# A change to a kernel

A Trainium2 kernel in raw Bass. Each change is traced through the code before it is run; then its result is given, and at the end why.

## The inputs

From the reference program:

~~~python
kernel_name = 'mk_seq_preln_d4_jaxref_r8_d91d40'
~~~

The reference program's inputs, by name, type and shape:

~~~text
L0_attn_x: float32 [4, 512, 128]
L0_attn_w_qkv: float32 [384, 128]
L0_attn_w_o: float32 [128, 128]
L0_ffn_q_node_w: float32 [15, 128]
L0_ffn_q_node_b: float32 [15]
L0_ffn_q_w1: float32 [16, 128, 64]
L0_ffn_q_b1: float32 [16, 64]
L0_ffn_q_w2: float32 [16, 64, 128]
L0_ffn_q_b2: float32 [16, 128]
L0_ffn_k_node_w: float32 [15, 128]
L0_ffn_k_node_b: float32 [15]
L0_ffn_k_w1: float32 [16, 128, 64]
L0_ffn_k_b1: float32 [16, 64]
L0_ffn_k_w2: float32 [16, 64, 128]
L0_ffn_k_b2: float32 [16, 128]
L0_ffn_v_node_w: float32 [15, 128]
L0_ffn_v_node_b: float32 [15]
L0_ffn_v_w1: float32 [16, 128, 64]
L0_ffn_v_b1: float32 [16, 64]
L0_ffn_v_w2: float32 [16, 64, 128]
L0_ffn_v_b2: float32 [16, 128]
L1_attn_Wq: float32 [128, 128]
L1_attn_Wk: float32 [128, 128]
L1_attn_Wv: float32 [128, 128]
L1_attn_Wout: float32 [128, 128]
L1_attn_bout: float32 [128]
L1_ffn_router_w: float32 [128, 16]
L1_ffn_router_b: float32 [16]
L1_ffn_w_gate: float32 [16, 128, 176]
L1_ffn_w_up: float32 [16, 128, 176]
L1_ffn_w_down: float32 [16, 176, 128]
L1_ffn_sw_gate: float32 [128, 176]
L1_ffn_sw_up: float32 [128, 176]
L1_ffn_sw_down: float32 [176, 128]
L2_attn_in_proj_w: float32 [256, 128]
L2_attn_conv_w: float32 [128, 1, 4]
L2_attn_conv_b: float32 [128]
L2_attn_x_proj_w: float32 [33, 128]
L2_attn_dt_proj_w: float32 [128, 1]
L2_attn_dt_proj_b: float32 [128]
L2_attn_A_log: float32 [128, 16]
L2_attn_out_proj_w: float32 [128, 128]
L2_ffn_Wg: float32 [128, 8]
L2_ffn_W1: float32 [8, 128, 256]
L2_ffn_W2: float32 [8, 128, 256]
L2_ffn_W3: float32 [8, 256, 128]
L3_attn_W_in: float32 [128, 128]
L3_attn_b_in: float32 [128]
L3_attn_W_gx: float32 [128, 128]
L3_attn_b_gx: float32 [128]
L3_attn_W_ga: float32 [128, 128]
L3_attn_b_ga: float32 [128]
L3_attn_a_param: float32 [128]
L3_attn_W_out: float32 [128, 128]
L3_attn_b_out: float32 [128]
L3_ffn_weight: float32 [8, 128, 128]
L3_ffn_bias: float32 [8, 128]
L3_ffn_router_weight: float32 [8, 128]
L3_ffn_router_bias: float32 [8]
~~~

## The kernel

This version passes the check below. Parts that the changes do not touch are left out, as marked.

~~~python
from contextlib import ExitStack
import numpy as np
import concourse.bass as bass
from concourse import mybir
F32 = mybir.dt.float32
BF16 = mybir.dt.bfloat16
U32 = mybir.dt.uint32
ALU = mybir.AluOpType
ACT = mybir.ActivationFunctionType
AX = mybir.AxisListType
P = 128
D = 128
NB, S = 4, 512
# ... lines 14 to 35 left out
NSTATE, DCONV = 16, 4
# ... lines 37 to 39 left out
def shape_constants():
    bf = mybir.dt.np(BF16)
    eye = np.eye(P, dtype=np.float32)
    center = (eye - np.float32(1.0 / D)).astype(np.float32)
    mean = np.full((P, P), 1.0 / D, np.float32)
    ones = np.ones((P, P), np.float32)
# ... lines 46 to 69 left out
    before = np.triu(np.ones((P, P), np.float32), 1)
# ... lines 71 to 77 left out
def build(nc, a, out):
    with ExitStack() as ctx:
        held = {}
        ctx.enter_context(nc.allow_non_contiguous_dma(reason="a bias goes one element to a partition"))
        def sb(name, shape, dt=F32):
            return ctx.enter_context(nc.sbuf_tensor("sb_" + name, shape, dt))
        def sem(name):
            if name not in held:
                held[name] = ctx.enter_context(nc.semaphore(name))
            return held[name]
        psum = ctx.enter_context(nc.psum_tensor("psum", [P, 8, S], F32))
        x = sb("x", [P, NB, S])
        h = sb("h", [P, NB, S])
        eye, center, mean, ones = (sb(n, [P, P]) for n in ("eye", "center", "mean", "ones"))
        sumspread, before, iota = sb("sumspread", [P, P]), sb("before", [P, P], BF16), sb("iota", [P, 16])
# ... lines 93 to 99 left out
        eps = sb("eps", [P, 1])
        one = sb("one", [P, 1])
        WV0, WO0, WQ1, WK1, WV1, WO1, WX2, WZ2, WOUT2, WSSM, WROUT3, WNODE = range(12)
        wT = sb("wT", [P, 12, D])
        nodeT = wT[:, WNODE, :]
# ... lines 105 to 111 left out
        b2 = sb("b2", [P, 3, D])
        node_b = sb("node_b", [P, 1])
        woT = sb("woT", [P, GROUPS, D])
        bout1 = sb("bout1", [P, 1])
        router1, router1_row = sb("router1", [P, E1]), sb("router1_row", [P, E1])
        shared_gate_up = sb("shared_gate_up", [P, 2 * P])
        HI = 64
        shared_hi = sb("shared_hi", [P, HI + F1R])
        shared_down = sb("shared_down", [P, 2, D])
        gate_up, down_ = sb("gate_up", [P, 2, 2, 2 * F1]), sb("down", [P, 2, 2, 2, D])
# ... lines 122 to 128 stand in the diff
        dt_w, dt_b = sb("dt_w", [P, 1]), sb("dt_b", [P, 1])
        a_neg = sb("a_neg", [P, NSTATE])
        dt_rep = sb("dt_rep", [P, P])
        wg2 = sb("wg2", [P, E2])
        W_IN, W_GX, W_GA, W_OUT = range(4)
        w_3 = sb("w_3", [P, 4, D])
        b_3 = sb("b_3", [P, 4])
        a_par = sb("a_par", [P, 4])
        half_b = sb("half_b", [P, 2])
        w_e3 = sb("w_e3", [P, E3, D])
        bias3 = sb("bias3", [P, D])
# ... lines 140 to 146 left out
        squares = view(0, 2 * S).rearrange("p (r s) -> p r s", r=2)
        rstd = view(2 * S, NB * S).rearrange("p (b s) -> p b s", b=NB)
        squares_one, centered_one, rstd_one = (view(12800 + S * n, S) for n in range(3))
        wraw = view(4096, 12 * D).rearrange("p (n d) -> p n d", n=12)
        rows = view(8192, NB * TT * D).rearrange("p (t d) -> p t d", d=D)
        part_r, part_b = view(14336, S)[0:2 * NSTATE], view(14848, S // 2, BF16)[0:2 * NSTATE]
# ... lines 153 to 210 left out
        gathered = view(6208, 2 * NT * D).rearrange("p (t k d) -> p t k d", t=NT, k=K1)
# ... lines 212 to 217 left out
        hidT = view(0, 4 * P).rearrange("p (r f t) -> p r f t", r=2, f=2)
        y_rows = view(512, 2 * PT * D).rearrange("p (r t d) -> p r t d", r=2, t=PT)
        blank = view(10240, 10 * ROW)
        blank_rows = blank.rearrange("p (r d) -> p r d", r=10)
        def batches(at):
            return view(at, NB * S).rearrange("p (b s) -> p b s", b=NB)
# ... lines 224 to 234 stand in the diff
        st3 = spare_k[:, 6 * S:7 * S]
        weight2, weight_rem = (view(at, NT * E2).rearrange("p (t e) -> p t e", t=NT) for at in (5120, 5248))
        weight_parts = view(6208, NT * KSTACK // 2, BF16).rearrange("p (t n) -> p t n", t=NT)
        sel3 = batches(8192)
        RP = 4
        picked = ring(512, RP)
# ... lines 241 to 246 left out
        expert_out = nc.dram_tensor("expert_out", [K1 * NTOK, D], F32, kind="Internal").ap()
        x_ready, ln_done = sem("x_ready"), sem("ln_done")
# ... lines 249 to 259 left out
        ATTN0, FFN0, ATTN1, FFN1, ATTN2, FFN2, ATTN3, FFN3 = range(8)
# ... lines 261 to 264 left out
        def x_before(stage):
            return NB * (stage + 1)
        X_ORDER = ((FFN2, 0), (ATTN3, 0), (FFN2, 1), (ATTN3, 1), (FFN2, 2), (FFN2, 3), (ATTN3, 2), (ATTN3, 3))
        LN_ORDER = ((ATTN3, 0), (ATTN3, 1), (ATTN3, 2), (FFN3, 0), (FFN3, 1), (ATTN3, 3), (FFN3, 2), (FFN3, 3))
        def x_after(stage, b):
            return x_before(FFN2) + X_ORDER.index((stage, b)) + 1
        def norm_of(stage, b):
            return NB * ATTN3 + LN_ORDER.index((stage, b)) + 1
        PARTS3 = ((0, 1), (2,), (3,))
        def outs_before(stage):
# ... lines 275 to 281 stand in the diff
                for c in range(per):
                    for k, step in enumerate(steps):
                        if step is None:
                            continue
                        if c >= k:
# ... lines 287 to 299 left out
        def _(sp):
            sp.dma_start(eye[:], a["c_eye"]).then_inc(sem("input_loaded"), 16)
            xr = a["L0_attn_x"].rearrange("b (t p) d -> p (b t) d", p=P)
            sp.dma_start(rows, xr).then_inc(sem("input_loaded"), 16)
            for t, n in ((center, "c_center"), (mean, "c_mean"), (ones, "c_ones")):
                sp.dma_start(t[:], a[n]).then_inc(sem("ln_consts"), 16)
            sp.wait_ge(sem("cleared"), 3)
            square = {WV0: a["L0_attn_w_qkv"][2 * D:3 * D, :], WO0: a["L0_attn_w_o"], WQ1: a["L1_attn_Wq"], WK1: a["L1_attn_Wk"],
                      WV1: a["L1_attn_Wv"], WO1: a["L1_attn_Wout"], WX2: a["L2_attn_in_proj_w"][0:D, :],
                      WZ2: a["L2_attn_in_proj_w"][D:2 * D, :], WOUT2: a["L2_attn_out_proj_w"], WSSM: a["L2_attn_x_proj_w"],
                      WROUT3: a["L3_ffn_router_weight"]}
            for n, src in square.items():
# ... lines 312 to 348 left out
            for n in range(4):
                sp.dma_start(result[n], blank[:, 0:8 * D]).then_inc(sem("result_cleared"), 16)
# ... lines 351 to 447 left out
            for n in range(NB * E2):
# ... lines 449 to 455 left out
                sp.dma_start(spread2[:, n % SPREAD2, :], weight_rows2[b, e:e + 1, :].broadcast_to([P, S])).then_inc(spread2_loaded[n % SPREAD2][0], 16)
            for b in range(NB):
# ... lines 458 to 462 left out
                for k in range(2):
                    es = slice(k * E3 // 2, (k + 1) * E3 // 2)
                    sp.dma_start(picks3[:, b % 2, es, :], pick_rows3[b:b + 1, es, :].broadcast_to([P, E3 // 2, S])).then_inc(
# ... lines 466 to 472 left out
        def _(pool):
            clears = [(wraw, 0.0), (b2[:], 0.0), (node_b[:], 0.0), (eps[:], EPS), (one[:], 1.0), (woT[:], 0.0),
# ... lines 475 to 485 left out
            pool.memset(blank_rows[:, :, D], SKIP).then_inc(sem("blank_marked"), 1)
            pool.wait_ge(setup, SETUP.index("row_numbers") + 1)
            pool.wait_ge(sem("table_cleared"), 64)
            pool.wait_ge(sem("exp1"), NB * GROUPS * GTILES - GTILES // 2)
            for p, part in enumerate(PARTS1):
                for b in part:
                    ts = slice(b * TT, (b + 1) * TT)
                    pool.wait_ge(sem("h_rows_ready"), b + 1)
                    nc.gpsimd.tensor_copy(h_rows[1][:, ts, 0:D], h_rows[0][:, ts, 0:D]).then_inc(sem("rows_doubled"), 1)
                    if b < NB - 1:
                        nc.gpsimd.tensor_tensor(x[:, b, :], x[:, b, :], h[:, b, :], ALU.add).then_inc(sem("h_added"), 1)
                pool.wait_ge(sem("rows_doubled"), part[-1] + 1)
                pool.wait_ge(setup, SETUP.index(f"places1_{p}") + 1)
# ... lines 499 to 504 left out
            nc.gpsimd.tensor_tensor(x[:, NB - 1, :], x[:, NB - 1, :], h[:, NB - 1, :], ALU.add).then_inc(sem("h_added"), 1)
# ... lines 506 to 510 left out
                        out=expert_out, out_offset=bass.IndirectOffsetOnAxis(ap=row_at[:, q % 2, j:j + 1], axis=0),
                        in_=y_rows[:, q % 2, j, :], in_offset=None, bounds_check=K1 * NTOK - 1,
                        oob_is_err=False).then_inc(y_stored[q % 2], 16)
            def drive_states(b, begin):
                for n in range(NSTATE):
                    pool.wait_ge(sem("b_spread"), b * NSTATE + n + 1)
# ... lines 517 to 524 stand in the diff
                nc.gpsimd.tensor_copy(sel3[0:E3, b, :], chosen_rows[0:E3, b, :]).then_inc(sem("sel3_ready"), 1)
        @block.tensor
        def _(pe):
            def bank(n, m=S):
                return psum[:, n, 0:m]
            def mm(out_, w, r, start=True, stop=True, **kw):
                return nc.tensor.matmul(out_, w, r, start=start, stop=stop, **kw)
            def norm_steps(s, ring=NB):
                n = NB * s
                def subtract_mean(b):
                    pe.wait_ge(x_ready, n + b + 1)
                    mm(bank(b % ring), center[:], x[:, b, :]).then_inc(sem("ln_centered"), 1)
                def variance(b):
                    pe.wait_ge(sem("ln_squared"), n + b + 1)
                    if b >= 2:
                        pe.wait_ge(sem("ln_logged"), n + b - 1)
                    mm(bank(4 + b % 2), mean[:], squares[:, b % 2, :]).then_inc(sem("ln_var"), 1)
                return subtract_mean, variance
            def center_one(s, b, at):
                n = NB * s
                pe.wait_ge(x_ready, n + b + 1)
                if b >= 1:
                    pe.wait_ge(ln_done, n + b)
                mm(bank(at), center[:], x[:, b, :]).then_inc(sem("ln_centered"), 1)
            def variance_one(s, b, at):
                pe.wait_ge(sem("ln_squared"), NB * s + b + 1)
                mm(bank(at), mean[:], squares_one).then_inc(sem("ln_var"), 1)
            def layer_norm(s):
                subtract_mean, variance = norm_steps(s)
                if s == 0:
                    pe.wait_ge(sem("ln_consts"), 48)
                    pe.wait_ge(x_ready, NB)
                for b in range(NB + 1):
                    if b < NB:
                        subtract_mean(b)
                    if b >= 1:
                        if s == 0 and b == 1:
                            pe.wait_ge(sem("wT_ready"), 3)
                        variance(b - 1)
            def stage_norm(s):
                layer_norm(s)
                pe.wait_ge(ln_done, NB * s + NB)
# ... lines 567 to 579 left out
            mm(psum[:, 0, 0:NB], wT[:, WV0, :], token_sum[:]).then_inc(sem("attn0_mm"), 1)
            pe.wait_ge(sem("attn0_out"), 1)
            mm(psum[:, 1, 0:NB], wT[:, WO0, :], value_sum[:]).then_inc(sem("attn0_mm"), 1)
            def project_q(b, at=6):
                pe.wait_ge(ln_done, b + NB * ATTN1 + 1)
                mm(bank(at), wT[:, WQ1, :], h[:, b, :]).then_inc(sem("qkv1_done"), 1)
            def project_k(b, at=6):
                mm(bank(at), wT[:, WK1, :], h[:, b, :]).then_inc(sem("qkv1_done"), 1)
            def project_v(b, at=6):
                pe.wait_ge(sem("kparts_ready"), b + 1)
                mm(bank(at), wT[:, WV1, :], h[:, b, :]).then_inc(sem("qkv1_done"), 1)
# ... lines 591 to 595 left out
            def nodes(b):
                pe.wait_ge(ln_done, NB * FFN0 + b + 1)
# ... lines 598 to 652 left out
            def beside_trees(b, c):
# ... lines 654 to 662 left out
                else:
# ... lines 664 to 669 left out
                    if 1 <= c <= 4:
                        if c == 1:
                            pe.wait_ge(x_ready, x_before(FFN0) + b - 1)
                            if b >= 2:
                                pe.wait_ge(sem("ln_logged"), NB * ATTN1 + b - 1)
# ... lines 675 to 717 left out
            def turn_maxima(b, g):
                n = GROUPS * b + g
                pe.wait_ge(sem("maxparts_ready"), n + 1)
                for t in range(TT):
                    m = mm(psum[0:4 * PARTS, 6, t * P:(t + 1) * P], maxparts[:, g % 2, t].rearrange("p i j -> p (i j)"), eye_b[:],
                           skip_group_check=True)
# ... lines 724 to 779 left out
            def attend_batch(b, first, last):
# ... lines 781 to 804 left out
                def beside(g, kt):
# ... lines 806 to 812 left out
                            pe.wait_ge(sem("ln_logged"), NB * FFN1 + b - 1)
# ... lines 814 to 846 left out
                    elif (g, kt) == (3, 0) and not last:
                        if first:
                            pe.wait_ge(sem("sums_logged"), n - 1)
                        else:
                            pe.wait_ge(x_ready, x_before(ATTN1) + b)
# ... lines 852 to 877 left out
            pe.wait_ge(setup, SETUP.index("eye_b") + 1)
# ... lines 879 to 882 left out
            for t in range(TT):
# ... lines 884 to 889 left out
                if t == 1:
                    pe.wait_ge(sem("ln_logged"), NB * ATTN1 + tail)
# ... lines 892 to 913 left out
            pe.wait_ge(ln_done, NB * ATTN1 + NB)
# ... lines 915 to 934 left out
            pe.wait_ge(setup, SETUP.index("chosen1_1") + 1)
# ... lines 936 to 943 left out
            pe.wait_ge(setup, SETUP.index("places1_1") + 1)
            score1(2, 1)
            turn_h(NB - 1, 7)
            pe.wait_ge(setup, SETUP.index("logits1_2") + 1)
# ... lines 948 to 956 left out
            def score_tokens(w, n, at, row=None):
                if row is not None:
                    mm(psum[:, at, 0:NT * n].rearrange("p (t e) -> p t e", t=NT), ones[:],
                       row[:].unsqueeze(1).broadcast_to([P, NT, n]), True, False, skip_group_check=True)
                for t in range(NT):
                    m = mm(psum[:, at, t * n:(t + 1) * n], h[:, t // TT, t % TT * P:(t % TT + 1) * P], w,
                           t == 0 and row is None, t == NT - 1, skip_group_check=True)
# ... lines 964 to 969 left out
            def turn_in(u, c, n, begin):
# ... lines 971 to 975 left out
                nc.tensor.transpose(psum[:, c % 2, 0:P], x_in[:, r, c % PT, 0:D], eye[:]).then_inc(sem("x1_turned"), 1)
# ... lines 977 to 984 left out
            def turn_hidden(u, c, n, begin):
# ... lines 986 to 988 left out
                for k in range(2):
                    m = nc.tensor.transpose(psum[:, 4 + c % 2, k * P:(k + 1) * P], hid_rows[:, c % 2, k * P:(k + 1) * P], eye[:])
                m.then_inc(sem("hid1_turned"), 1)
            def down(u, c, n, begin):
# ... lines 993 to 995 left out
                for rows_, p, e in tile(c):
                    for k in range(2):
                        m = mm(psum[rows_, 6 + c % 2, 0:D], hidT[:, c % 2, k, rows_], down_[:, p, e, k, :], k == 0, k == 1,
                               tile_position=(0, rows_.start))
                m.then_inc(sem("y1_done"), 1)
# ... lines 1001 to 1046 stand in the diff
                b, n = divmod(i, NSTATE)
                if i >= 2:
                    pe.wait_ge(sem("b_spread"), i - 1)
                mm(bank(i % 2), pick[:, n, :], wparts[:, b, :]).then_inc(sem("b_done"), 1)
            def spread_c(i):
                b, n = divmod(i, NSTATE)
                if i >= RC:
                    pe.wait_ge(sem("read_ready"), i - RC + 1)
                mm(bank(2 + i % RC), pick[:, NSTATE + n, :], wparts[:, b, :]).then_inc(sem("c_done"), 1)
            def add_state(i):
                pe.wait_ge(sem("read_ready"), i + 1)
                mm(bank(6), eye[:], read[:, i % 2, :], i % NSTATE == 0, i % NSTATE == NSTATE - 1).then_inc(sem("y_added"), 1)
            def project_out(b):
                pe.wait_ge(sem("ygate_ready"), b + 1)
                mm(bank(7), wT[:, WOUT2, :], ygate[:]).then_inc(sem("batch_out"), 1)
# ... lines 1062 to 1065 left out
            for i in range(NSCAN):
# ... lines 1067 to 1070 left out
                if i % NSTATE == 0 and i >= NSTATE:
                    project_out(i // NSTATE - 1)
# ... lines 1073 to 1093 left out
            def down2(n):
# ... lines 1095 to 1099 left out
                if i == 0 and b >= 2:
                    pe.wait_ge(x_ready, x_after(ATTN3, b - 2))
                mm(bank(7 - b % 2), w3_2[:, e, k, :], hid2[:, n % HID2, :], i == 0, i == NC2 - 1).then_inc(sem("down2_done"), 1)
            def center3(b, at):
                pe.wait_ge(x_ready, x_after(FFN2, b))
                if b >= 1:
                    pe.wait_ge(ln_done, norm_of(ATTN3, b - 1))
                mm(bank(at), center[:], x[:, b, :]).then_inc(sem("ln_centered"), 1)
            def variance3(b, at):
                pe.wait_ge(sem("ln_squared"), norm_of(ATTN3, b))
                mm(bank(at), mean[:], squares3).then_inc(sem("ln_var"), 1)
            def project3(b, at):
                pe.wait_ge(ln_done, norm_of(ATTN3, b))
# ... lines 1113 to 1121 left out
            def center4(b, at):
                pe.wait_ge(x_ready, x_after(ATTN3, b))
                mm(bank(at), center[:], x[:, b, :]).then_inc(sem("ln_centered"), 1)
            def variance4(b, at):
                pe.wait_ge(sem("ln_squared"), norm_of(FFN3, b))
                mm(bank(at), mean[:], squares4[:, b % 2, :]).then_inc(sem("ln_var"), 1)
            def score4(part, at):
                pe.wait_ge(ln_done, norm_of(FFN3, part[-1]))
# ... lines 1130 to 1192 left out
            def turn_out(b):
                pe.wait_ge(x_ready, x_before(FFN3) + b + 1)
# ... lines 1195 to 1227 left out
        def _(act):
            def bank(n, m=S):
                return psum[:, n, 0:m]
            def f(out_, in_, func, **kw):
                return nc.scalar.activation(out_, in_, func, **kw)
            LOG_EXP = "natural_log_exp_and_others"
            def square(n, b, ring=NB):
                act.wait_ge(sem("ln_centered"), n + b + 1)
                if b >= 2:
                    act.wait_ge(sem("ln_var"), n + b - 1)
                f(squares[:, b % 2, :], bank(b % ring), ACT.Square).then_inc(sem("ln_squared"), 1)
            def deviation(n, b):
                act.wait_ge(sem("ln_var"), n + b + 1)
                f(rstd[:, b, :], bank(4 + b % 2), ACT.Ln, bias=eps[:]).then_inc(sem("ln_logged"), 1)
                act.wait_ge(sem("ln_logged"), n + b + 1)
                f(rstd[:, b, :], rstd[:, b, :], ACT.Exp, scale=-0.5).then_inc(sem("ln_rstd"), 1)
            def center_and_square_one(s, b, at):
                act.wait_ge(sem("ln_centered"), NB * s + b + 1)
                f(centered_one, bank(at), ACT.Copy)
                f(squares_one, bank(at), ACT.Square).then_inc(sem("ln_squared"), 1)
            def deviation_one(s, b, at):
                act.wait_ge(sem("ln_var"), NB * s + b + 1)
                f(rstd_one, bank(at), ACT.Ln, bias=eps[:]).then_inc(sem("ln_logged"), 1)
                act.wait_ge(sem("ln_logged"), NB * s + b + 1)
                f(rstd_one, rstd_one, ACT.Exp, scale=-0.5).then_inc(sem("ln_rstd"), 1)
# ... lines 1253 to 1289 left out
            def copy_turned(b, t, at):
                act.wait_ge(sem("probs_turned0"), b * TT + t + 1)
                f(probsT0[:, :, t * P:(t + 1) * P], bank(at).rearrange("p (k q) -> p k q", k=TT),
                  ACT.Copy).then_inc(sem("probsT0"), 1)
# ... lines 1294 to 1325 left out
            def copy_max_rows(b, g):
# ... lines 1327 to 1330 left out
                f(max_rows[0:4 * PARTS, g % 2, :], psum[0:4 * PARTS, 6, :], ACT.Copy).then_inc(sem("max_rows_ready"), 1)
            def copy_heads(b, g):
# ... lines 1333 to 1336 left out
                f(head_raw, bank(HEADS_BANK), ACT.Copy).then_inc(sem("head_raw_ready"), 1)
            def invert_sums(b, g):
# ... lines 1339 to 1342 left out
                f(inverse, bank(MISC_BANK), ACT.Ln).then_inc(sem("sums_logged"), 1)
                act.wait_ge(sem("sums_logged"), n + 1)
                f(inverse, inverse, ACT.Exp, scale=-1.0).then_inc(sem("inverse_ready"), 1)
            def exp_router(p):
                ts = tiles_of(PARTS1[p])
                act.wait_ge(setup, SETUP.index(f"logits1_{p}") + 1)
                f(prob_r[:, ts, :], prob_r[:, ts, :], ACT.Exp).then_inc(sem("act_setup"), 1)
            def copy_h_rows(b, at):
                act.wait_ge(sem("h_turned"), b + 1)
                f(h_rows[0][:, b * TT:(b + 1) * TT, 0:D], bank(at).rearrange("p (t d) -> p t d", t=TT), ACT.Copy).then_inc(sem("h_rows_ready"), 1)
            def route_beside(g, kt):
                if (g, kt) == (0, 2):
                    exp_router(0)
                if (g, kt) == (1, 2):
                    act.wait_ge(setup, SETUP.index("row_numbers") + 1)
# ... lines 1358 to 1368 left out
            def exp_batch(b, first, last):
                for g in range(GROUPS):
                    n = GROUPS * b + g
                    begin = first and g == 0
                    for kt in range(TT):
                        for j in range(4):
# ... lines 1375 to 1378 left out
                            f(expT[:, kt % 2, j, :], bank(2 + i % 2), ACT.Exp).then_inc(sem("exp1"), 1)
# ... lines 1380 to 1399 left out
            center_and_square_one(FFN1, NB - 1, 7)
            deviation_one(FFN1, NB - 1, 6)
            def shared_gates(b):
# ... lines 1403 to 1406 left out
                f(shared_act0, bank(lo), ACT.Silu).then_inc(sem("shared_gate"), 1)
                f(shared_act1[HI:HI + F1R], psum[0:F1R, hi, :], ACT.Silu).then_inc(sem("shared_gate"), 1)
            shared_gates(0)
            nc.scalar.preload_act_table_set(LOG_EXP)
# ... lines 1411 to 1414 left out
            def copy_in(u, c, n, begin):
# ... lines 1416 to 1418 left out
                f(xT_in[:, c % 2, :], psum[:, c % 2, 0:P], ACT.Copy).then_inc(sem("xT1_ready"), 1)
            def gate(u, c, n, begin):
# ... lines 1421 to 1423 left out
                f(gate_act[:, c % 2, :], psum[:, 2 + c % 2, 0:F1], ACT.Silu).then_inc(sem("gate1_ready"), 1)
            def copy_out(u, c, n, begin):
# ... lines 1426 to 1429 left out
                f(y_rows[:, r, c % PT, :], psum[:, 6 + c % 2, 0:D], ACT.Copy).then_inc(sem("y1_ready"), 1)
            run_tiles(act, (copy_in, gate, None, copy_out))
            act.wait_ge(sem("attn2_loaded"), 80)
            nc.scalar.preload_act_table_set(LOG_EXP)
            f(a_neg[:], a_neg[:], ACT.Exp).then_inc(sem("act_setup"), 1)
            act.wait_ge(setup, SETUP.index("a_neg") + 1)
# ... lines 1436 to 1468 stand in the diff
                act.wait_ge(sem("b_done"), i + 1)
                if i >= RB:
                    act.wait_ge(sem("drive_ready"), i - RB + 1)
# ... lines 1472 to 1477 stand in the diff
            for i in range(COPIES_AHEAD):
                take_b(i)
            for i in range(NSCAN):
# ... lines 1481 to 1486 stand in the diff
            act.wait_ge(sem("attn3_loaded"), 16 * 9)
            f(a_par[:, 1:2], a_par[:, 0:1], ACT.Abs).then_inc(sem("act_setup"), 1)
            act.wait_ge(sem("act_setup"), 6)
            f(a_par[:, 1:2], a_par[:, 1:2], ACT.Exp, scale=-1.0).then_inc(sem("act_setup"), 1)
            act.wait_ge(sem("act_setup"), 7)
            f(a_par[:, 1:2], a_par[:, 1:2], ACT.Ln, bias=one[:]).then_inc(sem("act_setup"), 1)
            SILU_TANH, SQRT = "silu_and_others", "sqrt_and_others"
            nc.scalar.preload_act_table_set(SILU_TANH)
            def copy_weights2(b):
                act.wait_ge(sem("weights_turned2"), b + 1)
                f(turned2[0:E2, b, :], psum[0:E2, 6, :], ACT.Copy).then_inc(sem("turned2_ready"), 1)
            def silu2(n):
# ... lines 1499 to 1501 left out
                f(gact2[:, n % UP2, :], bank(2 * (n % UP2)), ACT.Silu).then_inc(sem("gact2_ready"), 1)
            def copy_and_square3(b, at):
                act.wait_ge(sem("ln_centered"), norm_of(ATTN3, b))
                f(centered3, bank(at), ACT.Copy)
                f(squares3, bank(at), ACT.Square).then_inc(sem("ln_squared"), 1)
            def deviation3(b, at):
                act.wait_ge(sem("ln_var"), norm_of(ATTN3, b))
                f(rstd3, bank(at), ACT.Ln, bias=eps[:]).then_inc(sem("ln_logged"), 1)
                act.wait_ge(sem("ln_logged"), norm_of(ATTN3, b))
                f(rstd3, rstd3, ACT.Exp, scale=-0.5).then_inc(sem("ln_rstd"), 1)
            def take_xw(b, at):
                act.wait_ge(sem("proj3_done"), 3 * b + 1)
                f(xw, bank(at), ACT.Identity, bias=b_3[:, W_IN:W_IN + 1]).then_inc(sem("xw_ready"), 1)
            def take_gate_x(b, at):
                act.wait_ge(sem("proj3_done"), 3 * b + 2)
                f(gx, bank(at), ACT.Tanh, bias=half_b[:, 0:1], scale=0.5).then_inc(sem("gx_ready"), 1)
            def take_gate_a(b, at):
                act.wait_ge(sem("proj3_done"), 3 * b + 3)
                f(ga, bank(at), ACT.Tanh, bias=half_b[:, 1:2], scale=0.5).then_inc(sem("ga_ready"), 1)
            def decays3(b):
                if b == 0:
                    act.wait_ge(setup, SETUP.index("apar_8") + 1)
                act.wait_ge(sem("ga_ready"), b + 1)
                f(dec, ga, ACT.Exp, scale=a_par[:, 2:3], bias=a_par[:, 2:3])
                f(drv, ga, ACT.Exp, scale=a_par[:, 3:4], bias=a_par[:, 3:4]).then_inc(sem("drv_step"), 1)
            def drive3(b):
                act.wait_ge(sem("drv_step"), b + 1)
                f(drv, drv, ACT.Sqrt, scale=-1.0, bias=one[:]).then_inc(sem("drv_ready"), 1)
            def square4(b, at):
                act.wait_ge(sem("ln_centered"), norm_of(FFN3, b))
                f(squares4[:, b % 2, :], bank(at), ACT.Square).then_inc(sem("ln_squared"), 1)
            def deviation4(b, at):
                act.wait_ge(sem("ln_var"), norm_of(FFN3, b))
                f(rstd4[:, b, :], bank(at), ACT.Ln, bias=eps[:]).then_inc(sem("ln_logged"), 1)
                act.wait_ge(sem("ln_logged"), norm_of(FFN3, b))
                f(rstd4[:, b, :], rstd4[:, b, :], ACT.Exp, scale=-0.5).then_inc(sem("ln_rstd"), 1)
            def copy_rows4(b, at):
                act.wait_ge(sem("rows3_turned"), b + 1)
                f(chosen_rows[0:E3, b, :], psum[0:E3, at, :], ACT.Copy).then_inc(sem("rows3_ready"), 1)
            def copy_out(b):
                act.wait_ge(sem("x_turned"), NB + b + 1)
                f(rows[:, b * TT:(b + 1) * TT, :], bank((3, 5, 1, 2)[b]).rearrange("p (t d) -> p t d", t=TT),
                  ACT.Copy).then_inc(sem("out_rows"), 1)
# ... lines 1545 to 1567 left out
            act.wait_ge(setup, SETUP.index("half_b") + 1)
# ... lines 1569 to 1605 left out
        def _(dve):
            v = nc.vector
            def bank(n, m=S):
                return psum[:, n, 0:m]
# ... lines 1610 to 1623 left out
            def normalize(n, b, ring=NB):
                dve.wait_ge(sem("ln_rstd"), n + b + 1)
                v.tensor_tensor(h[:, b, :], bank(b % ring), rstd[:, b, :], ALU.mult).then_inc(ln_done, 1)
# ... lines 1627 to 1632 left out
            def normalize_one(s, b):
                dve.wait_ge(sem("ln_rstd"), NB * s + b + 1)
                v.tensor_tensor(h[:, b, :], centered_one, rstd_one, ALU.mult).then_inc(ln_done, 1)
            MAX_STEPS = NB * GROUPS * PARTS + NB
            def add_to_x(b, n):
                v.tensor_tensor(x[:, b, :], bank(n), x[:, b, :], ALU.add).then_inc(x_ready, 1)
# ... lines 1639 to 1791 left out
            class Routing1:
# ... lines 1793 to 1823 left out
                def place(self):
# ... lines 1825 to 1838 left out
                    v.tensor_copy(scatter_at[:, :, ts], scatter_f[:, :, ts]).then_inc(setup, 1)
            routings = [Routing1(p, at, counts_at) for p, (at, counts_at) in enumerate(((MISC_BANK, 0), (0, 1), (1, 6)))]
            def number_rows():
# ... lines 1842 to 1844 left out
                m.then_inc(setup, 1)
# ... lines 1846 to 1925 left out
            v.memset(hid_rows, 0.0).then_inc(setup, 1)
# ... lines 1927 to 1937 left out
            def add_shared(b):
                dve.wait_ge(sem("shared_out"), b + 1)
                dve.wait_ge(sem("h_added"), b + 1)
                v.tensor_tensor(x[:, b, :], bank(7), x[:, b, :], ALU.add).then_inc(sem("shared_added"), 1)
# ... lines 1942 to 1950 left out
            def find_rows(u, c, begin):
# ... lines 1952 to 1955 left out
                v.tensor_copy(row_at[:, r, :], x_in[:, r, :, D]).then_inc(sem("rows_known"), 1)
            def hidden_rows(u, c, n, begin):
# ... lines 1958 to 1962 left out
                v.tensor_tensor(hid_rows[:, c % 2, 0:F1], psum[:, 2 + c % 2, F1:2 * F1], gate_act[:, c % 2, :],
                                ALU.mult).then_inc(sem("hid1_ready"), 1)
# ... lines 1965 to 1970 left out
            def combine(b):
                dve.wait_ge(gathered_sem[b], 16 * K1)
                for t in range(b * TT, (b + 1) * TT):
                    m = v.tensor_scalar(gathered[:, t, 0, :], gathered[:, t, 0, :], pair_weight1[:, 0, t:t + 1], None, ALU.mult)
                m.then_inc(sem("max_step"), 1)
                dve.wait_ge(sem("max_step"), NB * GROUPS * PARTS + b + 1)
                for t in range(b * TT, (b + 1) * TT):
                    m = v.scalar_tensor_tensor(gathered[:, t, 0, :], gathered[:, t, 1, :], pair_weight1[:, 1, t:t + 1],
                                               gathered[:, t, 0, :], ALU.mult, ALU.add)
                m.then_inc(sem("combined"), 1)
            def add_routed(b):
                dve.wait_ge(sem("batch_out"), b + outs_before(FFN1) + 1)
                add_to_x(b, 6 + b % 2)
            dve.wait_ge(sem("wT_ready"), 3)
            v.tensor_scalar(dt_rep[:], ones[:], wT[:, WSSM, 2 * NSTATE:2 * NSTATE + 1], None, ALU.mult).then_inc(setup, 1)
# ... lines 1986 to 1999 stand in the diff
                st.then(lambda: v.tensor_copy(part_b, part_r))
# ... lines 2001 to 2029 stand in the diff
                dve.wait_ge(sem("drive_ready"), i + 1)
                if i >= RB:
                    dve.wait_ge(sem("read_ready"), i - RB + 1)
                v.tensor_tensor_scan(state[:, i % RB, :], bank(4 + i % RD), drive[:, i % RB, :], 0.0,
                                     ALU.mult, ALU.add).then_inc(sem("scanned"), 1)
            def read_state(i):
# ... lines 2036 to 2039 left out
                v.tensor_tensor(read[:, i % 2, :], bank(2 + i % RC), state[:, i % RB, :], ALU.mult).then_inc(sem("read_ready"), 1)
            def gate_batch(b):
                dve.wait_ge(sem("y_added"), b * NSTATE + NSTATE)
                dve.wait_ge(sem("zgate_ready"), NB)
                v.tensor_tensor(ygate[:], bank(6), zgate[:, b, :], ALU.mult).then_inc(sem("ygate_ready"), 1)
            def add_batch(b):
                dve.wait_ge(sem("batch_out"), b + outs_before(ATTN2) + 1)
                add_to_x(b, 7)
            for i in range(NSCAN + 1):
                b, n = divmod(i, NSTATE)
                if i < NSCAN:
                    scan(i)
                if b >= 1 and n == 1:
                    gate_batch(b - 1)
                if i >= 1:
# ... lines 2055 to 2060 stand in the diff
            def product2(n):
                dve.wait_ge(sem("gact2_ready"), n + 1)
                if n >= PROD2:
                    dve.wait_ge(sem("hid2_ready"), n - PROD2 + 1)
                v.tensor_tensor(prod2[:, n % PROD2, :], bank(2 * (n % UP2) + 1), gact2[:, n % UP2, :], ALU.mult).then_inc(sem("prod2_ready"), 1)
            def hidden2(n):
# ... lines 2067 to 2072 left out
                v.tensor_tensor(hid2[:, n % HID2, :], spread2[:, at % SPREAD2, :], prod2[:, n % PROD2, :], ALU.mult).then_inc(sem("hid2_ready"), 1)
# ... lines 2074 to 2080 left out
            v.tensor_tensor(peak1, top1[:, :, 1], top1[:, :, 0], ALU.subtract).then_inc(setup, 1)
# ... lines 2082 to 2084 left out
            st.did(v.tensor_scalar(sum1_inv, sum1, 1.0, None, ALU.add))
            st.then(lambda: v.reciprocal(pair_weight[:, 0, :], sum1_inv))
            st.then(lambda: v.tensor_tensor(pair_weight[:, 1, :], sum1, pair_weight[:, 0, :], ALU.mult))
            product2(1)
            st.wait()
            for k, one_hot in enumerate((first1, second1)):
                st.did(v.tensor_tensor(one_hot[:, :, 0:E2], one_hot[:, :, 0:E2], each(pair_weight[:, k, :], E2), ALU.mult))
            st.wait()
            st.end()
            v.tensor_tensor(weight2, first1[:, :, 0:E2], second1[:, :, 0:E2], ALU.add).then_inc(sem("route_weights"), 1)
            dve.wait_ge(sem("act_setup"), 8)
            v.scalar_tensor_tensor(a_par[:, 1:2], a_par[:, 0:1], 0.0, a_par[:, 1:2], ALU.max, ALU.add).then_inc(setup, 1)
            dve.wait_ge(setup, SETUP.index("apar") + 1)
            v.tensor_scalar(a_par[:, 2:3], a_par[:, 1:2], -4.0, None, ALU.mult)
            v.tensor_scalar(a_par[:, 3:4], a_par[:, 1:2], -8.0, None, ALU.mult).then_inc(setup, 1)
            def normalize3(b):
                dve.wait_ge(sem("ln_rstd"), norm_of(ATTN3, b))
                v.tensor_tensor(h[:, b, :], centered3, rstd3, ALU.mult).then_inc(ln_done, 1)
            def gate_input3(b):
                dve.wait_ge(sem("gx_ready"), b + 1)
                v.scalar_tensor_tensor(gx, gx, 1.0, xw, ALU.add, ALU.mult).then_inc(sem("max_step"), 1)
            def recur3(b):
                dve.wait_ge(sem("max_step"), MAX_STEPS + 2 * b + 1)
                dve.wait_ge(sem("drv_ready"), b + 1)
                v.scalar_tensor_tensor(gx, gx, 0.5, drv, ALU.mult, ALU.mult).then_inc(sem("max_step"), 1)
                dve.wait_ge(sem("max_step"), MAX_STEPS + 2 * b + 2)
                v.tensor_tensor_scan(st3, dec, gx, 0.0, ALU.mult, ALU.add).then_inc(sem("state3_ready"), 1)
            def add_batch_attn3(b, at):
                dve.wait_ge(sem("batch_out"), b + outs_before(ATTN3) + 1)
                v.scalar_tensor_tensor(x[:, b, :], bank(at), b_3[:, W_OUT:W_OUT + 1], x[:, b, :], ALU.add, ALU.add).then_inc(x_ready, 1)
            def normalize4(b, at):
                dve.wait_ge(sem("ln_rstd"), norm_of(FFN3, b))
                v.tensor_tensor(h[:, b, :], bank(at), rstd4[:, b, :], ALU.mult).then_inc(ln_done, 1)
            def route4(p, at):
# ... lines 2119 to 2128 left out
                v.tensor_tensor(chosen3[:, ts, :], first1[:, ts, 0:E3], second1[:, ts, 0:E3], ALU.add).then_inc(sem("route_weights"), 1)
# ... lines 2130 to 2173 left out
            for b in range(NB):
                for e in range(E3):
# ... lines 2176 to 2181 left out
                    v.tensor_tensor(picked[:, e % RP, :], h[:, b, :], picks3[:, b % 2, e, :], ALU.mult).then_inc(sem("picked_ready"), 1)
# ... lines 2183 to 2197 left out
~~~

## The check

Each version is built for the chip and then run in the instruction-level simulator with its race detector on. The run must end, and the outputs must be finite and agree with the reference within bounds. A version can fail by a data race, a semaphore race, a deadlock, NaN or inf, wrong values, a read of memory that it has not written, or a refusal by the build. The simulator fills memory that was never written with NaN and refuses most reads of bytes that still belong to an earlier tile.

## Change 1, to the kernel above

~~~diff
--- before.py
+++ after.py
@@ -122,7 +122,7 @@
         v32 = sb("v32", [P, TT, HEADS, 32])
         qstack = sb("qstack", [P, HEADS, S], BF16)
         kstack = sb("kstack", [P, HEADS, S], BF16)
-        xpad = sb("xpad", [P, NB, DCONV - 1 + S])
+        wconv = sb("wconv", [P, DCONV, D])
         conv_diag = sb("conv_diag", [P, DCONV, P])
         ygate = sb("ygate", [P, S])
         conv_w, conv_b = sb("conv_w", [P, DCONV]), sb("conv_b", [P, 1])
@@ -224,11 +224,12 @@
         def ring(at, n):
             return view(at, n * S).rearrange("p (r s) -> p r s", r=n)
         dt, dtx, zgate = (batches(NB * S * n) for n in range(3))
-        xconv, dtl, dtv = batches(6144), batches(10240), batches(12288)
         RB, RC, RD = 4, 2, 2
         drive, bcast_b, state = (ring(6144 + RB * S * n, RB) for n in range(3))
         read = ring(6144 + 3 * RB * S, 2)
         spare_q, spare_k = (t[:].rearrange("p h s -> p (h s)").bitcast(F32) for t in (qstack, kstack))
+        dtv, dtl = (spare_q[:, NB * S * n:NB * S * (n + 1)].rearrange("p (b s) -> p b s", b=NB) for n in range(2))
+        xconv = spare_k[:, 0:NB * S].rearrange("p (b s) -> p b s", b=NB)
         squares3, centered3, rstd3, xw, gx, ga, dec, drv = (spare_q[:, S * n:S * (n + 1)] for n in range(8))
         squares4 = spare_k[:, 0:2 * S].rearrange("p (r s) -> p r s", r=2)
         rstd4 = spare_k[:, 2 * S:6 * S].rearrange("p (b s) -> p b s", b=NB)
@@ -275,7 +276,7 @@
             return NB * (FFN0, FFN1, ATTN2, ATTN3).index(stage)
         setup = sem("setup")
         SETUP = ("eye_b", "row_numbers", "logits1_0", "chosen1_0", "places1_0", "logits1_1", "chosen1_1", "places1_1", "hid1",
-                 "logits1_2", "chosen1_2", "places1_2", "dt_rep", "a_neg", "xpad", "half_b", "gap2", "apar", "apar_8")
+                 "logits1_2", "chosen1_2", "places1_2", "dt_rep", "a_neg", "conv_diag", "half_b", "wconv", "gap2", "apar", "apar_8")
         def run_tiles(engine, steps):
             per = 2 * PT
             def turn_of(u, begin):
@@ -517,8 +518,8 @@
                     if n >= RB or not begin:
                         pool.wait_ge(sem("scanned"), b * NSTATE + n - RB + 1)
                     nc.gpsimd.tensor_tensor(drive[:, n % RB, :], dtx[:, b, :], bcast_b[:, n % RB, :], ALU.mult).then_inc(sem("drive_ready"), 1)
-            pool.wait_ge(sem("dtx_ready"), NB)
             for b in range(NB):
+                pool.wait_ge(sem("dtx_ready"), b + 1)
                 drive_states(b, b == 0)
             for b in range(NB):
                 pool.wait_ge(sem("rows3_ready"), b + 1)
@@ -1001,46 +1002,72 @@
             pe.wait_ge(sem("shared_added"), NB)
             run_tiles(pe, (turn_in, gate_and_up, turn_hidden, down))
             pe.wait_ge(sem("ffn1_loaded"), 16 * N_FFN1)
-            pe.wait_ge(setup, SETUP.index("xpad") + 1)
-            subtract_mean, variance = norm_steps(ATTN2, 2)
+            pe.wait_ge(setup, SETUP.index("conv_diag") + 1)
+            mm(bank(0), ones[:], conv_diag[:].rearrange("p k d -> p (k d)")).then_inc(sem("conv_spread"), 1)
+            N2LN = NB * ATTN2
             def turn_back(b):
                 pe.wait_ge(sem("combined"), b + 1)
                 if b >= 2:
-                    pe.wait_ge(x_ready, x_before(FFN1) + b - 1)
+                    pe.wait_ge(sem("ln_logged"), N2LN + b - 1)
                 for t in range(TT):
                     m = nc.tensor.transpose(psum[:, 6 + b % 2, t * P:(t + 1) * P], gathered[:, b * TT + t, 0, :], eye[:])
                 m.then_inc(sem("batch_out"), 1)
-            def project_in(b):
-                pe.wait_ge(ln_done, NB * ATTN2 + b + 1)
-                mm(bank(b % 2), wT[:, WX2, :], h[:, b, :])
-                mm(bank(2 + b % 2), wT[:, WZ2, :], h[:, b, :]).then_inc(sem("proj2_done"), 1)
+            def center2(b):
+                pe.wait_ge(x_ready, N2LN + b + 1)
+                if b >= 2:
+                    pe.wait_ge(ln_done, N2LN + b - 1)
+                mm(bank(b % 2), center[:], x[:, b, :]).then_inc(sem("ln_centered"), 1)
+            def variance2(b):
+                pe.wait_ge(sem("ln_squared"), N2LN + b + 1)
+                mm(bank(6 + b % 2), mean[:], squares[:, b % 2, :]).then_inc(sem("ln_var"), 1)
+            def project_z(b):
+                pe.wait_ge(ln_done, N2LN + b + 1)
+                if b >= 2:
+                    pe.wait_ge(sem("zgate_ready"), b - 1)
+                mm(bank(2 + b % 2), wT[:, WZ2, :], h[:, b, :]).then_inc(sem("z_done"), 1)
             def convolve(b):
-                pe.wait_ge(sem("xin_ready"), b + 1)
+                if b == 0:
+                    pe.wait_ge(setup, SETUP.index("wconv") + 1)
                 if b >= 2:
                     pe.wait_ge(sem("xconv_ready"), b - 1)
-                for k in range(DCONV):
-                    m = mm(bank(4 + b % 2), conv_diag[:, k, :], xpad[:, b, k:k + S], k == 0, k == DCONV - 1)
+                for back in range(DCONV):
+                    m = mm(psum[:, 4 + b % 2, back:S], wconv[:, DCONV - 1 - back, :], h[:, b, 0:S - back], back == 0, back == DCONV - 1,
+                           skip_group_check=True)
                 m.then_inc(sem("conv_ready"), 1)
             def state_inputs(b):
                 pe.wait_ge(sem("xconv_ready"), b + 1)
-                mm(bank(2 + b % 2), wT[:, WSSM, :], xconv[:, b, :])
-                mm(bank(4 + b % 2), dt_rep[:], xconv[:, b, :]).then_inc(sem("ssm_done"), 1)
+                if b == 0:
+                    pe.wait_ge(ln_done, N2LN + NB)
+                if b >= 2:
+                    pe.wait_ge(sem("bc_parts"), b - 1)
+                mm(bank(6 + b % 2), dt_rep[:], xconv[:, b, :])
+                mm(bank(b % 2), wT[:, WSSM, :], xconv[:, b, :]).then_inc(sem("ssm_done"), 1)
             turn_back(0)
-            for b in range(NB + 1):
-                if b < NB:
-                    subtract_mean(b)
-                if b >= 1:
-                    project_in(b - 1)
-                    convolve(b - 1)
-                if b + 1 < NB:
-                    turn_back(b + 1)
-                if b < NB:
-                    if b >= 2:
-                        pe.wait_ge(sem("bc_parts"), b - 1)
-                    variance(b)
-                if b >= 1:
-                    state_inputs(b - 1)
+            pe.wait_ge(setup, SETUP.index("wconv") + 1)
+            center2(0)
+            turn_back(1)
+            variance2(0)
+            center2(1)
+            project_z(0)
+            turn_back(2)
+            variance2(1)
+            convolve(0)
+            center2(2)
+            turn_back(3)
+            variance2(2)
+            project_z(1)
+            center2(3)
+            convolve(1)
+            variance2(3)
+            convolve(2)
+            project_z(2)
+            state_inputs(0)
+            convolve(3)
+            project_z(3)
+            for b in range(1, NB):
+                state_inputs(b)
             pe.wait_ge(sem("bc_parts"), NB)
+            pe.wait_ge(sem("zgate_ready"), NB)
             NSCAN = NB * NSTATE
             B_AHEAD = 5
             def spread_b(i):
@@ -1436,33 +1463,32 @@
             def conv_silu(b):
                 act.wait_ge(sem("conv_ready"), b + 1)
                 f(xconv[:, b, :], bank(4 + b % 2), ACT.Silu, bias=conv_b[:]).then_inc(sem("xconv_ready"), 1)
+            def gate_silu(b):
+                act.wait_ge(sem("z_done"), b + 1)
+                f(zgate[:, b, :], bank(2 + b % 2), ACT.Silu).then_inc(sem("zgate_ready"), 1)
+            def deviation2(b):
+                n = NB * ATTN2 + b + 1
+                act.wait_ge(sem("ln_var"), n)
+                f(rstd[:, b, :], bank(6 + b % 2), ACT.Ln, bias=eps[:]).then_inc(sem("ln_logged"), 1)
+                act.wait_ge(sem("ln_logged"), n)
+                f(rstd[:, b, :], rstd[:, b, :], ACT.Exp, scale=-0.5).then_inc(sem("ln_rstd"), 1)
             def softplus(b):
                 n = 3 * b
-                for i in range(2):
-                    act.wait_ge(sem("dtv_ready"), b + i + 1)
-                    f(dtl[:, b + i, :], dtv[:, b + i, :], ACT.Abs).then_inc(sem("dtl_step"), 1)
-                for i in range(2):
-                    act.wait_ge(sem("dtl_step"), n + i + 1)
-                    f(dtl[:, b + i, :], dtl[:, b + i, :], ACT.Exp, scale=-1.0).then_inc(sem("dtl_step"), 1)
-                for i in range(2):
-                    act.wait_ge(sem("dtl_step"), n + 2 + i + 1)
-                    f(dtl[:, b + i, :], dtl[:, b + i, :], ACT.Ln, bias=one[:]).then_inc(sem("dtl_step"), 1)
-            for b in range(NB + 1):
-                if b < NB:
-                    square(NB * ATTN2, b, 2)
-                if b >= 1:
-                    act.wait_ge(sem("proj2_done"), b)
-                    f(xpad[:, b - 1, DCONV - 1:], bank((b - 1) % 2), ACT.Copy).then_inc(sem("xin_ready"), 1)
-                    f(zgate[:, b - 1, :], bank(2 + (b - 1) % 2), ACT.Silu).then_inc(sem("zgate_ready"), 1)
-                    conv_silu(b - 1)
-                if b < NB:
-                    nc.scalar.preload_act_table_set(LOG_EXP)
-                    deviation(NB * ATTN2, b)
-                if b == NB - 1:
-                    softplus(0)
+                act.wait_ge(sem("dtv_ready"), b + 1)
+                f(dtl[:, b, :], dtv[:, b, :], ACT.Abs).then_inc(sem("dtl_step"), 1)
+                act.wait_ge(sem("dtl_step"), n + 1)
+                f(dtl[:, b, :], dtl[:, b, :], ACT.Exp, scale=-1.0).then_inc(sem("dtl_step"), 1)
+                act.wait_ge(sem("dtl_step"), n + 2)
+                f(dtl[:, b, :], dtl[:, b, :], ACT.Ln, bias=one[:]).then_inc(sem("dtl_step"), 1)
+            for b in range(NB):
+                square(NB * ATTN2, b, 2)
+                deviation2(b)
+            nc.scalar.preload_act_table_set("silu_and_others")
+            for b in range(NB):
+                conv_silu(b)
+                gate_silu(b)
             nc.scalar.preload_act_table_set(LOG_EXP)
-            softplus(NB - 2)
-            act.wait_ge(sem("dtx_ready"), NB)
+            softplus(0)
             NSCAN = NB * NSTATE
             COPIES_AHEAD = 3
             def take_b(i):
@@ -1472,6 +1498,8 @@
                 f(bcast_b[:, i % RB, :], bank(i % 2), ACT.Copy).then_inc(sem("b_spread"), 1)
             def decay_of(i):
                 b, n = divmod(i, NSTATE)
+                if n == 0:
+                    act.wait_ge(sem("dt_ready"), b + 1)
                 if i >= RD:
                     act.wait_ge(sem("scanned"), i - RD + 1)
                 f(bank(4 + i % RD), dt[:, b, :], ACT.Exp, scale=a_neg[:, n:n + 1]).then_inc(sem("decay_ready"), 1)
@@ -1481,6 +1509,8 @@
                 decay_of(i)
                 if i + COPIES_AHEAD < NSCAN:
                     take_b(i + COPIES_AHEAD)
+                if i in (2, 5, 8):
+                    softplus(i // 3 + 1)
             layer_norm(FFN2)
             act.wait_ge(setup, SETUP.index("gap2") + 1)
             f(sum1, peak1, ACT.Exp).then_inc(sem("act_setup"), 1)
@@ -1986,14 +2016,17 @@
             dve.wait_ge(sem("act_setup"), 4)
             v.tensor_scalar(a_neg[:], a_neg[:], -1.0, None, ALU.mult).then_inc(setup, 1)
             for k in range(DCONV):
-                v.tensor_scalar(conv_diag[:, k, :], eye[:], conv_w[:, k:k + 1], None, ALU.mult)
-            v.memset(xpad[:, :, 0:DCONV - 1], 0.0).then_inc(setup, 1)
+                m = v.tensor_scalar(conv_diag[:, k, :], eye[:], conv_w[:, k:k + 1], None, ALU.mult)
+            m.then_inc(setup, 1)
             dve.wait_ge(sem("attn3_loaded"), 16 * 9)
             v.tensor_scalar(half_b[:], b_3[:, W_GX:W_GA + 1], 0.5, None, ALU.mult).then_inc(setup, 1)
+            dve.wait_ge(sem("conv_spread"), 1)
+            v.tensor_tensor(wconv[:], bank(0).rearrange("p (k d) -> p k d", k=DCONV),
+                            wT[:, WX2, :].unsqueeze(1).broadcast_to([P, DCONV, D]), ALU.mult).then_inc(setup, 1)
             def state_inputs(b):
                 dve.wait_ge(sem("ssm_done"), b + 1)
-                v.tensor_scalar(dtv[:, b, :], bank(4 + b % 2), dt_w[:], dt_b[:], ALU.mult, ALU.add).then_inc(sem("dtv_ready"), 1)
-                bcp = psum[0:2 * NSTATE, 2 + b % 2, :]
+                v.tensor_scalar(dtv[:, b, :], bank(6 + b % 2), dt_w[:], dt_b[:], ALU.mult, ALU.add).then_inc(sem("dtv_ready"), 1)
+                bcp = psum[0:2 * NSTATE, b % 2, :]
                 st = Steps("k_step", b, 4, NB * PARTS)
                 st.did(v.tensor_copy(wparts[0:32, b, :], bcp))
                 st.then(lambda: v.tensor_tensor(part_r, bcp, wparts[0:32, b, :], ALU.subtract))
@@ -2001,29 +2034,31 @@
                 st.then(lambda: v.tensor_copy(wparts[32:64, b, :], part_b))
                 st.end()
                 v.tensor_tensor(wparts[64:96, b, :], part_r, part_b, ALU.subtract).then_inc(sem("bc_parts"), 1)
+            def normalize2(b):
+                dve.wait_ge(sem("ln_rstd"), NB * ATTN2 + b + 1)
+                v.tensor_tensor(h[:, b, :], bank(b % 2), rstd[:, b, :], ALU.mult).then_inc(ln_done, 1)
+            def steps_taken(b):
+                dve.wait_ge(sem("dtl_step"), 3 * b + 3)
+                dve.wait_ge(sem("dtv_ready"), b + 1)
+                v.scalar_tensor_tensor(dt[:, b, :], dtv[:, b, :], 0.0, dtl[:, b, :], ALU.max,
+                                       ALU.add).then_inc(sem("dt_ready"), 1)
+                dve.wait_ge(sem("dt_ready"), b + 1)
+                v.tensor_tensor(dtx[:, b, :], dt[:, b, :], xconv[:, b, :], ALU.mult).then_inc(sem("dtx_ready"), 1)
             combine(0)
             add_routed(0)
-            def steps_taken(b):
-                for i in range(2):
-                    dve.wait_ge(sem("dtl_step"), 3 * b + 4 + i + 1)
-                    dve.wait_ge(sem("dtv_ready"), b + i + 1)
-                    v.scalar_tensor_tensor(dt[:, b + i, :], dtv[:, b + i, :], 0.0, dtl[:, b + i, :], ALU.max,
-                                           ALU.add).then_inc(sem("dt_ready"), 1)
-                for i in range(2):
-                    dve.wait_ge(sem("dt_ready"), b + i + 1)
-                    v.tensor_tensor(dtx[:, b + i, :], dt[:, b + i, :], xconv[:, b + i, :], ALU.mult).then_inc(sem("dtx_ready"), 1)
-            for b in range(NB + 2):
-                if b >= 2:
-                    state_inputs(b - 2)
-                if b + 1 < NB:
-                    combine(b + 1)
-                if b + 1 < NB:
-                    add_routed(b + 1)
-                if b < NB:
-                    normalize(NB * ATTN2, b, 2)
-                if b == NB:
-                    steps_taken(0)
-            steps_taken(NB - 2)
+            combine(1)
+            add_routed(1)
+            combine(2)
+            normalize2(0)
+            add_routed(2)
+            combine(3)
+            normalize2(1)
+            add_routed(3)
+            normalize2(2)
+            normalize2(3)
+            for b in range(NB):
+                state_inputs(b)
+            steps_taken(0)
             NSCAN = NB * NSTATE
             def scan(i):
                 dve.wait_ge(sem("decay_ready"), i + 1)
@@ -2055,6 +2090,8 @@
                     read_state(i - 1)
                 if b >= 1 and n == 4:
                     add_batch(b - 1)
+                if i in (5, 8, 11):
+                    steps_taken(i // 3)
             gate_batch(NB - 1)
             add_batch(NB - 1)
             layer_norm(FFN2)
~~~

### Trace

1. The hunks, in the diff's order.
 - `xpad` (4·515 fp32) is replaced by `wconv` [P,4,128].
 - `dtv`, `dtl`, `xconv` move from view offsets 12288, 10240, 6144 into `spare_q` and `spare_k`.
 - `SETUP` renames "xpad" to "conv_diag" and adds "wconv" after "half_b".
 - Pool waits `dtx_ready` per batch instead of NB at once.
 - PE gets a `conv_spread` matmul in bank 0, new `center2`, `variance2`, `project_z`, `convolve`, `state_inputs`, and a hand-written order over banks 0-7.
 - ACT gets `gate_silu`, `deviation2`, single-batch `softplus`, and reordered calls; `decay_of` gains a `dt_ready` wait, and the scan loop runs `softplus(1..3)`.
 - DVE builds `wconv`, gets `normalize2` and a single-batch `steps_taken`, and the scan loop runs `steps_taken(1..3)`.

2. Do the moved buffers fit? `squares3 ... drv` already slice eight S-wide pieces from `spare_q`, so 8·S fp32 exist: `dtv` takes 0:4S and `dtl` 4S:8S. `st3` ends at 7S in `spare_k`, and `xconv` takes 0:4S. The attention 3 users of those bytes come after the scan, whose `steps_taken(3)` is at i = 11. Space shrinks, since 2048 bytes replace 8240 per partition. This closes.

3. Do the setup counts agree? DVE increments in the order a_neg, conv_diag (on the last of four `tensor_scalar`), half_b, wconv, then later gap2. The tuple has conv_diag 14, half_b 15, wconv 16, gap2 17. All printed waits use `SETUP.index`. The order matches.

4. Is `wconv` right? `mm(bank(0), ones[:], conv_diag...)` gives conv_w[d,k] on every partition, in 512 fp32 columns, one bank. DVE multiplies by `wT[:, WX2, :]` broadcast over k, with one PSUM input and one SBUF input, which is legal. `convolve` uses tap `DCONV - 1 - back` on `h[:, b, 0:S - back]` into columns back:S. back = 0 is tap 3, the current token; back = 3 is tap 0 into columns 3:512. That equals the old zero-padded sum. The first matmul covers the whole bank with start, so the shorter ones accumulate. Values agree.

5. Can PE and DVE stick at the start? PE waits conv_diag, issues the spread, then `turn_back(0)`. DVE waits `conv_spread`, writes `wconv`, then runs `combine(0)` and `add_routed(0)`. PE waits "wconv" before `center2(0)` overwrites bank 0. No cycle.

6. Banks 6 and 7 in the new order. `variance2(0)` writes bank 6 after `center2(0)` saw x_ready 17, so `add_routed(0)` has read it. `turn_back(2)` waits ln_logged 17, so the Ln has read bank 6. `variance2(1)` follows `center2(1)` (x_ready 18). `turn_back(3)` waits ln_logged 18, `variance2(2)` follows x_ready 19, and `variance2(3)` follows x_ready 20. Each reuse is ordered.

7. Banks 0 and 1. `center2(2)` waits ln_done 17 and `center2(3)` waits 18, so `normalize2(0)` and `normalize2(1)` have finished with them. `state_inputs(0)` waits ln_done 20 before banks 6 and 0; `state_inputs(2)` waits bc_parts 1. These hold too.

8. Who orders `h[:, b, :]` for `convolve`? Its own waits are "wconv" at b = 0 and `xconv_ready` at b >= 2; neither is on `ln_done`. The issue order on PE must supply it.
 - `convolve(0)` comes after `project_z(0)`, which waited ln_done 17.
 - `convolve(1)` comes after `project_z(1)`, ln_done 18.
 - `convolve(2)` stands before `project_z(2)`: the lines are `variance2(3)`, `convolve(2)`, `project_z(2)`. It needs ln_done 19.
 - `convolve(3)` comes after `state_inputs(0)`, which waited ln_done 20.

9. Does some indirect chain cover `normalize2(2)` before `convolve(2)`? The largest ln_done PE has waited is 18, in `center2(3)`. x_ready 20 there comes from `add_routed(3)`, and DVE issues `add_routed(3)` and only then `normalize2(2)`, so that says nothing of it. `variance2(3)` waits ln_squared 20, from ACT `square(3)`, whose waits are ln_centered 20 and ln_var 18. `xconv_ready` 1 comes from ACT `conv_silu(0)`, which follows `deviation2(3)` in ACT's queue. ACT's waits there are ln_var 20, ln_logged 20 and conv_ready 1, all produced by PE or ACT. ACT did issue the Exp that lets `normalize2(2)` start (ln_rstd 19), but nothing reports that DVE finished. So PE reads `h[:, 2, 0:S - back]` with no edge from DVE's write of `h[:, 2, :]`. The Trainium skill (the architecture page) states that the engines run in parallel and synchronize only through semaphores, so this pair is unordered. By timing the write probably lands first, since `conv_silu(0)` runs later than the Exp for batch 2; that is no ordering.

10. Remaining places: deadlock after this? `conv_silu(0)` needs conv_ready 1, issued before `center2(2)`. `project_z(2)` needs zgate_ready 1, and `gate_silu(0)` follows `conv_silu(0)`. `convolve(3)` needs xconv_ready 2, from `conv_silu(1)`, after z_done 1. `project_z(3)` needs zgate_ready 2. All progress.

11. Scan loop: `decay_of(0)` waits dt_ready 1 from `steps_taken(0)`, fed by `softplus(0)`. `softplus(1)` runs after i = 2 on ACT; `steps_taken(1)` runs after i = 5 on DVE, needing dtl_step 6. Batch 1 first needs dt_ready 2 at i = 16. `softplus(3)` gives dtl_step 12 at i = 8, before `steps_taken(3)` at i = 11. Pool's `dtx_ready` b + 1 matches one increment per batch. `drive` at 6144 no longer overlays `xconv`, so its early start is safe. PE waits bc_parts 4 and zgate_ready 4 before the scan reuses banks 0-3.

12. Weighing: arithmetic, banks, counts and progress hold. The one open pair is `convolve(2)` reading `h` batch 2 against `normalize2(2)` writing it, unordered on every schedule. The forecast is a report by the race detector.

Verdict before the run: it fails with a data race (chance of passing: 6 in 100).

### Result

The version failed with a data race.

~~~text
RaceCondition: Single-core race (core 0)
READ(sb_h) without proper synchronization with prior op WRITE(sb_h) which is DVE instruction #673, but this READ is only synchronized with DVE instructions through #672.
Prior Instruction I-8400 : DVE TensorTensor wait:S[ln_rstd]>=19 out=[dt.float32@sb_h_set+1024:[[2048, 128], [1, 512]]] in=[dt.float32@psum_set:[[4096, 128], [1, 512]], dt.float32@sb_scr_set+2048:[[15360, 128], [1, 512]]] op=AluOpType.mult  update:S[ln_done]++1
Current Instruction I-4024 :  PE Matmult wait:S[xconv_ready]>=1 out=[dt.float32@psum_set+2048:[[4096, 128], [1, 512]]] in=[dt.float32@sb_h_set+1024:[[2048, 128], [1, 512]], dt.float32@sb_wconv_set+384:[[512, 128], [1, 128]]] start_tensor_calc=True stop_tensor_calc=False tile_size=(128, 128) tile_position=(0, 0) 
~~~

## Trying a fix

Step 9 found this fault. DVE #673, the write of `sb_h` from offset 1024 behind `ln_rstd` 19, is `normalize2(2)`. The PE read behind `xconv_ready` 1 is the first matmul of `convolve(2)`, synchronized only through #672. It needs `ln_done` 19.

~~~diff
--- before.py
+++ after.py
@@ -1027,4 +1027,5 @@
                 mm(bank(2 + b % 2), wT[:, WZ2, :], h[:, b, :]).then_inc(sem("z_done"), 1)
             def convolve(b):
+                pe.wait_ge(ln_done, N2LN + b + 1)
                 if b == 0:
                     pe.wait_ge(setup, SETUP.index("wconv") + 1)
~~~

With N2LN = 16, `convolve(2)` waits for `ln_done` 19, which `normalize2(2)` raises. The other three batches already had their counts, so their waits add no order. `normalize2(2)` needs `turn_back(3)` and `variance2(2)`, both issued earlier on PE, and no later PE work, so no cycle arises. The buffers and banks traced show no second race; an overlap with a left-out line remains the main risk. Chance of passing: 88 in 100.

The patched version passed the check.

The pass confirms that the added `ln_done` wait closes the reported race, and the patch cures the fault. It was not run on a chip. It gives up only the chance for `convolve(2)` to start before `normalize2(2)` has finished; for batches 0, 1 and 3 the wait repeats a count already awaited. By the code, issuing `project_z(2)` before `convolve(2)` would also order the read, but no run tested that.

## Why change 1 failed

The rule that decides the case is that engines run independently and are ordered only through semaphores, which the Trainium skill (the architecture page) states. The hazard is therefore real on a chip. ACT's later work before `xconv_ready` 1 makes a stale read unlikely there (not run). In the old kernel `convolve` read the copy `xpad` behind `xin_ready`, and `project_in` waited `ln_done` ahead of that copy.

The trace in hindsight. Steps 8 and 9 decided it, and both hold: they found the one `convolve` call whose `ln_done` count no earlier PE wait supplies.

Step 2 on the later users of `spare_q` and `spare_k`, and step 3 on the increments around gap2, rest partly on left-out lines. The patched version keeps those parts unchanged, so its pass settles them for the check. It likewise settles the bank and progress claims of steps 6, 7, 10 and 11 for the simulator only.

To carry over. When a matmul's operand changes from a staged copy to the buffer that another engine writes, and the issue order is written by hand, check for every trip that a wait precedes the read and is met only after that trip's write has completed: for example, a wait on that writer's semaphore at that trip's count or a later one, or a chain of waits through other engines that begins with the completion of that write. A wait on an earlier instruction of the writer's queue does not cover the next one.
